# A change to a kernel

A Trainium2 kernel in raw Bass. Each change is traced through the code before it is run; then its result is given, and at the end why.

## The inputs

From the reference program:

~~~python
kernel_name = 'mk_perceiver_d1_seqx_r8_f3d151'
~~~

The reference program's inputs, by name, type and shape:

~~~text
x: float32 [32, 32, 256]
ctx_512: float32 [32, 257, 64]
L0_xattn_Wq: float32 [2048, 256]
L0_xattn_w_kc_q: float32 [16, 128, 192]
L0_xattn_w_kc_kv: float32 [16, 128, 64]
L0_xattn_W_qr: float32 [16, 192, 64]
L0_xattn_W_kr: float32 [16, 64, 64]
L0_xattn_Wo: float32 [256, 2048]
L0_attn_wq_codes: float32 [256, 2048]
L0_attn_wq_scales: float32 [8, 2048]
L0_attn_bq: float32 [2048]
L0_attn_wk_codes: float32 [256, 2048]
L0_attn_wk_scales: float32 [8, 2048]
L0_attn_bk: float32 [2048]
L0_attn_wv_codes: float32 [256, 2048]
L0_attn_wv_scales: float32 [8, 2048]
L0_attn_bv: float32 [2048]
L0_attn_wo_codes: float32 [2048, 256]
L0_attn_wo_scales: float32 [64, 256]
L0_attn_bo: float32 [256]
L0_ffn_router_weight: float32 [64, 256]
L0_ffn_gate_up_proj: float32 [64, 256, 192]
L0_ffn_down_proj: float32 [64, 96, 256]
~~~

## The kernel

This version passes the check below. Parts that the changes do not touch are left out, as marked.

~~~python
import concourse.bass as bass
from concourse import mybir
from contextlib import ExitStack
B, S, D = 32, 32, 256
NL, DC, DQ, R = 257, 64, 192, 64
H, HD = 16, 128
F = H * HD
E, I, TOPK, CAP = 64, 96, 8, 128
P = 128
T = B * S // P
BT = P // S
DCH = D // P
HP = H // 2
ROWS = BT * H * S // P
RB = ROWS // BT
QC = DQ // 2
GH = 4
# ... lines 18 to 30 stand in the diff
NLINKS = 5 + 3 * NEWTON
XLINKS = NLINKS + 2 * BT
SLINKS = NLINKS + 5
RLINKS = 11
NB = 8
# ... lines 36 to 42 stand in the diff
        def sb(name, shape, dt=f32):
            return ctx.enter_context(nc.sbuf_tensor(name, shape, dt))
        def sem(name):
            return ctx.enter_context(nc.semaphore(name))
        bank = [ctx.enter_context(nc.psum_tensor(f"bank{n}", [P, 512], f32)) for n in range(8)]
# ... lines 48 to 50 left out
        before = sb("before", [P, P], bf16)
        ones16 = sb("ones16", [P, P], bf16)
# ... lines 53 to 67 stand in the diff
        C = sb("C", [P, BT, 3, DC])
        Ct = sb("Ct", [P, BT, 3, DC])
        Cr = sb("Cr", [P, BT, 3, 2, DC])
        KT = sb("KT", [P, 2, NL])
        h1 = sb("h1", [P, D])
        h1T = sb("h1T", [P, DCH, P])
        qT = sb("qT", [P, BT, HP, S])
        pr = sb("pr", [P, 2 * RB, NL])
# ... lines 76 to 79 left out
        On = sb("On", [P, 2, RB, DC])
# ... lines 81 to 89 stand in the diff
        space = sb("space", [P, SPACE])
        at = [0]
        def cut(n, parts=P):
            a = at[0]
            at[0] += n
            assert at[0] <= SPACE
            return space[0:parts, a:a + n]
        fWq = [cut(GH * D).rearrange("p (h d) -> p h d", h=GH) for _ in range(2)]
        fkq = [cut(GH * DQ).rearrange("p (h d) -> p h d", h=GH) for _ in range(2)]
        fqr = [cut(GH * 2 * R, QC).rearrange("p (h c d) -> p h c d", h=GH, c=2) for _ in range(2)]
        fkr = [cut(GH * R, DC).rearrange("p (h d) -> p h d", h=GH) for _ in range(2)]
        fkv = [cut(GH * DC).rearrange("p (h d) -> p h d", h=GH) for _ in range(2)]
        fWo = [cut(DCH * GH * HD).rearrange("p (c h d) -> p c h d", c=DCH, h=GH) for _ in range(2)]
# ... lines 103 to 108 left out
        fQ = cflat[:, 512:512 + GH * DC].rearrange("p (h d) -> p h d", h=GH)
        at[0] = 0
# ... lines 111 to 118 stand in the diff
        oh = cut(TOPK * E).rearrange("p (k e) -> p k e", k=TOPK)
        oh2 = cut(TOPK * E).rearrange("p (k e) -> p k e", k=TOPK)
        diag = sb("diag", [P, H, P])
        h2 = sb("h2", [P, D])
        h3 = sb("h3", [P, D])
        st2 = sb("st2", [P, 6])
        mv2 = sb("mv2", [P, 2])
        rs2 = sb("rs2", [P, 2])
# ... lines 127 to 131 left out
        topi = sb("topi", [P, TOPK], u32)
        topf = sb("topf", [P, TOPK])
        ntop = sb("ntop", [P, 1])
        etop = sb("etop", [P, TOPK])
        esum = sb("esum", [P, 1])
        einv = sb("einv", [P, 1])
        mask = sb("mask", [P, E], bf16)
        count = sb("count", [P, E], bf16)
        sv = sb("sv", [P, E])
        sv2 = sb("sv2", [P, E])
        slotf = sb("slotf", [P, TOPK])
        slot = sb("slot", [P, TOPK], u32)
        slots = sb("slots", [P, T, TOPK], u32)
        wts = sb("wts", [P, T, TOPK])
# ... lines 146 to 153 stand in the diff
        hh = Wf[0:I, 2816:3072].rearrange("p (n t) -> p n t", n=2)
        ye = Wf[:, 3072:4096].rearrange("p (n d) -> p n d", n=4)
        got = Wf[:, 4096:8192].rearrange("p (n k d) -> p n k d", n=2, k=TOPK)
        gslot = sb("gslot", [P, 2, TOPK], u32)
# ... lines 158 to 164 stand in the diff
        got_in = [sem("gathered0"), sem("gathered1")]
# ... lines 166 to 172 stand in the diff
        xf = [sem("x_filled0"), sem("x_filled1")]
        xd = [sem("x_drained0"), sem("x_drained1")]
        x_link, r_link, n_link, sT_ready, h1_ready, rope_link, roped, scored, maxed, expd, transposed, pt_ready, summed, last_ready, on_ready = (
            sem(n) for n in ("x_link", "r_link", "n_link", "sT_ready", "h1_ready", "rope_link", "roped", "scored", "maxed", "expd", "transposed",
# ... lines 177 to 184 stand in the diff
        gs_ready, y_link, y_ready = (sem(n) for n in ("gather_slots_ready", "y_link", "y_ready"))
        passed = sem("passed")
        def alone(e):
            e.sem_inc(passed, 1)
        block = ctx.enter_context(nc.Block())
        XBANK = (bank[4], bank[5])
        SBANK = (bank[6], bank[7])
        def xpos(name, i, more=1):
# ... lines 193 to 245 stand in the diff
            def load_rows(ex, n):
                e.dma_start(xe[:, n], XE[bass.ds(ex * CAP, CAP), :]).then_inc(xe_in[n], 16)
# ... lines 248 to 265 left out
        def _(e):
            links = [0]
            def link(ins):
                links[0] += 1
                ins.then_inc(pool_link, 1)
                e.wait_ge(pool_link, links[0])
            link(e.memset(ident[:, :], 0.0))
            e.affine_select(out=ident[:, :], in_=ident[:, :], compare_op=ALU.not_equal, fill=1.0, base=0,
                            pattern=[[-1, P]], channel_multiplier=1).then_inc(consts, 1)
# ... lines 275 to 281 stand in the diff
            e.wait_ge(tab_in, 16 * 2)
            def rope(i):
                e.wait_ge(ctx_ld, i * 48 + 48)
                half = DC // 2
# ... lines 286 to 298 left out
            def last_rows(i, b):
# ... lines 300 to 303 left out
                    e.wait_ge(xf[1], i * (len(XS) // 2))
                e.tensor_tensor(On[:, b % 2], Cr[:, b, 2, 0, :].unsqueeze(1).to_broadcast([P, RB, DC]),
                                pr[:, RB * (b % 2):RB * (b % 2) + RB, NL - 1:NL].to_broadcast([P, RB, DC]),
                                ALU.mult).then_inc(last_ready, 1)
            def scatter(j):
                e.wait_ge(slot_ready, j + 1)
                alone(e)
                for k in range(TOPK):
                    e.indirect_dma_start(XE[:, :], bass.IndirectOffsetOnAxis(ap=slot[:, k:k + 1], axis=0), h3[:, :], None,
# ... lines 313 to 328 stand in the diff
                for b in range(BT):
                    last_rows(i, b)
                    if b == 0 and m is not None:
                        scatter(m)
            tile(1, None)
            with e.Fori(1, T - 1) as j:
                tile(j + 1, j - 1)
            scatter(T - 2)
            scatter(T - 1)
            with e.Fori(0, E // NB) as j:
                for n in range(NB):
                    e.wait_ge(e_ye, j * NB + n + 1)
                    alone(e)
                    e.dma_start(YE[bass.ds(j * (NB * CAP) + n * CAP, CAP), :], ye[:, n % 4]).then_inc(ye_out[n % 4], 16)
# ... lines 343 to 353 left out
        def _(e):
# ... lines 355 to 357 left out
            with nc.allow_non_contiguous_dma(reason="biases of 2048 elements"):
# ... lines 359 to 365 stand in the diff
                    e.wait_ge(f_t, g + 1)
                    for p in range(2):
                        e.copy(fkqT[:, 2 * p:2 * p + 2], bank[p][0:QC, :].rearrange("p (h c d) -> p h c d", h=2, c=2)).then_inc(f_ta, 1)
# ... lines 369 to 375 stand in the diff
            def x_use(name, i):
                bk_, need = xpos(name, i)
                src = XBANK[bk_]
                e.wait_ge(xf[bk_], need)
                if name == "hT":
                    dst, s = h1T[:, :, :], src[:, 0:D].rearrange("p (c t) -> p c t", c=DCH)
# ... lines 382 to 399 left out
            def copy_row(i, r):
# ... lines 401 to 403 left out
                e.copy(pT[:, r % 2], bank[2][:, 0:2 * P].rearrange("p (c t) -> p c t", c=2)).then_inc(pt_ready, 1)
# ... lines 405 to 420 stand in the diff
                elif name == "log":
                    e.wait_ge(top_ready, j + 1)
                    e.activation(etop[:, :], top[:, :], ACT.Exp, bias=ntop[:, :], accum_out=esum[:, :]).then_inc(e_ready, 1)
# ... lines 424 to 427 left out
            def tile(i, j, m):
# ... lines 429 to 431 left out
                def uses(names):
# ... lines 433 to 439 stand in the diff
                            exp_row(i, r)
                        if 1 <= r <= ROWS:
                            copy_row(i, r - 1)
                        for name in X_AT.get(r, ()):
# ... lines 444 to 451 stand in the diff
            tile(1, 0, None)
# ... lines 453 to 467 left out
                experts(j, False)
# ... lines 469 to 476 stand in the diff
            LINKS = {"x": (x_link, XLINKS), "s": (s_link, SLINKS), "r": (r_link, RLINKS), "n": (n_link, 0)}
            def link(ins, which, base):
                done[which] = done.get(which, 0) + 1
                s, n = LINKS[which]
                ins.then_inc(s, 1)
                e.wait_ge(s, base * n + done[which])
            def root(var, y, t, which, base):
# ... lines 484 to 486 left out
                for _ in range(NEWTON):
                    link(e.tensor_tensor(t, y, y, ALU.mult), which, base)
# ... lines 489 to 501 stand in the diff
                    g = j * 2 + half
                    e.wait_ge(f_t, g + 1)
                    for p in range(2):
                        e.tensor_copy(fqrT[:, 2 * p:2 * p + 2], bank[2 + p][0:R, 0:4 * QC].rearrange("p (h c d) -> p h c d", h=2, c=2)).then_inc(f_td, 1)
                    e.tensor_copy(fkrT, bank[4][0:R, 0:GH * DC].rearrange("p (h d) -> p h d", h=GH)).then_inc(f_td, 1)
                    e.wait_ge(f_g, g + 1)
# ... lines 508 to 514 stand in the diff
                alone(e)
                link(e.bn_stats(st[:, :], src), which, base)
                alone(e)
                link(e.bn_aggr(mv[:, :], st[:, :]), which, base)
                root(mv[:, 1:2], rs[:, 0:1], rs[:, 1:2], which, base)
                e.tensor_scalar(dst[:, :], src, mv[:, 0:1], rs[:, 0:1], ALU.subtract, ALU.mult).then_inc(ready, 1)
# ... lines 521 to 540 left out
            def softmax_sum(j):
                e.wait_ge(s_expd, j + 1)
                link(e.tensor_reduce(ssum[:, :], sS, AX.X, ALU.add), "s", j)
                link(e.reciprocal(sinv[:, :], ssum[:, :]), "s", j)
# ... lines 545 to 547 left out
            def s_use(name, j):
                bk_, need = spos(name, j)
                src = SBANK[bk_]
# ... lines 551 to 558 stand in the diff
                    link(e.tensor_reduce(smax[:, :], s3, AX.X, ALU.max), "s", j)
# ... lines 560 to 573 stand in the diff
                    e.wait_ge(sd[bk_], need + FREE)
                    alone(e)
# ... lines 576 to 611 stand in the diff
                            max_row(i, r)
                        if r % RB == 1 and r > RB:
# ... lines 614 to 635 stand in the diff
            tile(None, T - 1, T - 2)
# ... lines 637 to 654 left out
            def combine(t, n, m):
                e.wait_ge(got_in[n], m * (16 * TOPK) + 16 * TOPK)
                acc = X[:, bass.ds(t, 1), :].rearrange("p o d -> p (o d)")
                for k in range(TOPK):
                    ins = e.scalar_tensor_tensor(acc, got[:, n, k], wts[:, bass.ds(t, 1), k:k + 1].rearrange("p o k -> p (o k)"),
# ... lines 660 to 673 left out
        @block.tensor
# ... lines 675 to 681 stand in the diff
            ins.then_inc(rw_t, 1)
            e.wait_ge(rwT_ready, 1)
            with e.Fori(0, GROUPS // 2) as j:
                for half in range(2):
# ... lines 686 to 713 left out
                    for h in range(GH):
                        for c in range(DCH):
                            ins = e.matmul(bank[2][:, c * 256 + h * DC:c * 256 + (h + 1) * DC], fWq[half][:, h, c * P:(c + 1) * P], fQ[:, h, :], start=True, stop=True)
# ... lines 717 to 722 stand in the diff
                e.wait_ge(xd[bk_], need - 1 + FREE)
# ... lines 724 to 772 left out
                ins.then_inc(summed, 1)
# ... lines 774 to 780 stand in the diff
                    for c in range(DCH):
                        ins = e.transpose(dst[:, c * P:(c + 1) * P], src[:, c * P:(c + 1) * P], ident[:, :])
                elif name[0] in "qk":
                    wait_pos(e, sd, spos("hT", j))
# ... lines 785 to 792 stand in the diff
                        for q in range(4):
                            qs = slice(32 * q, 32 * q + 32)
# ... lines 795 to 812 stand in the diff
                        ins = e.matmul(dst[:, 0:E], h3T[:, k, :], rwT[:, k, :], start=k == 0, stop=k == DCH - 1)
                elif name == "pos":
# ... lines 815 to 821 stand in the diff
                e.sem_inc(sf[bk_], 1)
                e.sem_inc(sd[bk_], 1)
            def tile(i, j, m):
                def uses(names):
                    for name in names:
                        if j is None and m is None:
                            continue
                        t = m if name in ROUTER else j
# ... lines 830 to 842 stand in the diff
                            score_row(i, r)
# ... lines 844 to 847 left out
                        for name in X_AT.get(r, ()):
# ... lines 849 to 860 stand in the diff
            with e.Fori(1, T - 1) as j:
# ... lines 862 to 929 left out
~~~

## The check

Each version is built for the chip and then run in the instruction-level simulator with its race detector on. The run must end, and the outputs must be finite and agree with the reference within bounds. A version can fail by a data race, a semaphore race, a deadlock, NaN or inf, wrong values, a read of memory that it has not written, or a refusal by the build. The simulator fills memory that was never written with NaN and refuses most reads of bytes that still belong to an earlier tile.

## Change 1, to the kernel above

~~~diff
--- before.py
+++ after.py
@@ -18,13 +18,13 @@
 GROUPS = H // GH
 NOSLOT = E * CAP
 XS = ["hT", "qa", "qb", "kt0", "kt1", "cT0", "kt2", "cT1", "kt3", "cT2", "cT3", "out"]
-SS = ["hT", "q0", "rT", "q1", "log", "q2", "q3", "k0", "pos", "k1", "k2", "k3", "sc", "v0", "v1", "v2", "v3",
+SS = ["hT", "q0", "q1", "q2", "q3", "k0", "k1", "rT", "k2", "k3", "sc", "log", "v0", "v1", "v2", "pos", "v3",
       "pv0", "pv1", "pv2", "pv3", "wo"]
 ROUTER = ("rT", "log", "pos")
-AHEAD = ["hT", "q0", "rT", "q1", "log"]
-BEHIND = {0: ["q2"], 1: ["q3"], 2: ["k0", "pos"], 3: ["k1"], 4: ["k2"], 5: ["k3"], 6: ["sc"], 7: ["v0"], 8: ["v1"],
-          9: ["v2"], 10: ["v3"], 12: ["pv0"], 14: ["pv1"], 17: ["pv2"], 18: ["pv3"], 19: ["wo"]}
-assert AHEAD + sum(BEHIND.values(), []) == SS
+BEHIND = {0: ["hT"], 1: ["q0", "q1"], 2: ["q2", "q3"], 3: ["k0", "k1"], 4: ["rT", "k2", "k3"], 5: ["sc", "log"],
+          6: ["v0"], 7: ["v1"], 8: ["v2"], 9: ["pos", "v3"], 11: ["pv0"], 12: ["pv1"], 13: ["pv2"], 14: ["pv3"],
+          15: ["wo0"], 16: ["wo1"], 17: ["wo2"], 18: ["wo3"]}
+WS = 16.0
 X_AT = {2: ["kt1"], 6: ["cT0", "kt2"], 10: ["cT1", "kt3"], 14: ["cT2"], 18: ["cT3"], 19: ["out"]}
 STEPS = ROWS + 4
 NEWTON = 3
@@ -36,7 +36,7 @@
 FREE = 1
 def build(nc, x, ctx_in, Wq, kcq, kckv, Wqr, Wkr, Wo_x, codes, scales, bq, bk, bv, bo, rw, gup, dnp,
           rope_cos, rope_sin, out):
-    f32, bf16, u32 = mybir.dt.float32, mybir.dt.bfloat16, mybir.dt.uint32
+    f32, bf16, f16, u32 = mybir.dt.float32, mybir.dt.bfloat16, mybir.dt.float16, mybir.dt.uint32
     ALU, ACT, AX = mybir.AluOpType, mybir.ActivationFunctionType, mybir.AxisListType
     ctx = ExitStack()
     with ctx:
@@ -53,15 +53,16 @@
         iota_i = sb("iota_i", [P, E], mybir.dt.int32)
         iota_e = sb("iota_e", [P, E])
         slot0 = sb("slot0", [P, E])
-        X = sb("X", [P, T, D])
+        X = sb("X", [P, T + 1, D])
         M = sb("M", [P, DCH, H * DC])
         N = sb("N", [P, HP, D])
-        W = sb("W", [P, 8, 2048])
+        Wh = sb("Wh", [P, 8, 2048], f16)
+        Wl = sb("Wl", [P, 8, 2048], f16)
         bqk = sb("bqk", [P, 2, H])
         bvT = sb("bvT", [P, H])
-        bo_row = sb("bo_row", [1, D])
+        bvh = sb("bvh", [P, H], f16)
+        bvl = sb("bvl", [P, H], f16)
         obias = sb("obias", [P, D])
-        onerow = sb("onerow", [1, P])
         rwT = sb("rwT", [P, DCH, E])
         cosT = sb("cosT", [P, 3, DC])
         sinT = sb("sinT", [P, 3, DC])
@@ -81,9 +82,9 @@
         cT = sb("cT", [P, HP, P])
         st1 = sb("st1", [P, 6])
         mv1 = sb("mv1", [P, 2])
-        st0 = sb("st0", [P, T, 6])
-        mv0 = sb("mv0", [P, T, 2])
-        rs0 = sb("rs0", [P, 2, T])
+        st0 = sb("st0", [P, T + 1, 6])
+        mv0 = sb("mv0", [P, T + 1, 2])
+        rs0 = sb("rs0", [P, 2, T + 1])
         rs1 = sb("rs1", [P, 2])
         rwr = h1[0:E, :]
         SPACE = 4 * 2048 + 2 * 256 + 2 * 512 + 2 * 512
@@ -111,8 +112,8 @@
         qS = cut(H * P).rearrange("p (h t) -> p h t", h=H)
         kS = cut(H * P).rearrange("p (h t) -> p h t", h=H)
         V = cut(F)
-        oT = cut(H * P).rearrange("p (h t) -> p h t", h=H)
-        h2T = cut(DCH * P).rearrange("p (c t) -> p c t", c=DCH)
+        oTh, oTl = (cut(H * P // 2).bitcast(f16).rearrange("p (h t) -> p h t", h=H) for _ in range(2))
+        h2h, h2l = (cut(DCH * P // 2).bitcast(f16).rearrange("p (c t) -> p c t", c=DCH) for _ in range(2))
         h3T = cut(DCH * P).rearrange("p (c t) -> p c t", c=DCH)
         sS = cut(H * S).rearrange("p (h t) -> p h t", h=H)
         sT = cut(H * S).rearrange("p (h t) -> p h t", h=H)
@@ -146,8 +147,10 @@
         ring = sb("ring", [P, NB * (DCH * 2 * I + D)])
         gu = ring[:, 0:NB * DCH * 2 * I].rearrange("p (n c f) -> p n c f", n=NB, c=DCH)
         dn = ring[0:I, NB * DCH * 2 * I:].rearrange("p (n d) -> p n d", n=NB)
-        scl = ring[:, 0:4096].rearrange("p (n f) -> p n f", n=2)
-        Wf = W[:, :, :].rearrange("p u f -> p (u f)")
+        parts = [t.rearrange("p (n f) -> p n f", n=2) for t in (
+            ring[:, 0:2048], ring[:, 2048:4096], pr[:, :, :].rearrange("p a b -> p (a b)")[:, 0:2048],
+            diag[:, :, :].rearrange("p a b -> p (a b)"))]
+        Wf = Wh[:, :, :].rearrange("p u f -> p (u f)").bitcast(f32)
         xe = Wf[:, 0:2048].rearrange("p (n d) -> p n d", n=NB)
         xeT = Wf[:, 2048:2560].rearrange("p (n c t) -> p n c t", n=2, c=DCH)
         sg = Wf[0:I, 2560:2816].rearrange("p (n t) -> p n t", n=2)
@@ -158,7 +161,7 @@
         x_in, tab_in, rw_in, bias_in, ctx_ld, zero_out = (sem(n) for n in (
             "x_in", "tables_in", "router_in", "biases_in", "context_in", "zero_out"))
         fold_in = [sem("fold_in0"), sem("fold_in1")]
-        w_in = [sem("w_in0"), sem("w_in1")]
+        w_in = [sem(f"w_in{n}") for n in range(4)]
         ew_in = [sem(f"expert_weights_in{n}") for n in range(NB)]
         xe_in = [sem(f"expert_rows_in{n}") for n in range(NB)]
         ye_out = [sem(f"expert_out{n}") for n in range(4)]
@@ -166,7 +169,8 @@
         scat, h3_free, stored = sem("scattered"), sem("h3_free"), sem("stored")
         consts, iotas, zeroed, pool_link, rw_t, rwT_ready, ob_mm, ob_ready, w_done = (sem(n) for n in (
             "consts", "iotas", "zeroed", "pool_link", "router_transposed", "rwT_ready", "obias_summed",
-            "obias_ready", "w_dequantised"))
+            "obias_ready", "w_done"))
+        w_mul, w_high, bv_split = sem("w_dequantised"), sem("w_high"), sem("bv_split")
         f_t, f_ta, f_td, f_g, f_gd, f_n, f_na, f_q, f_qd, f_m, f_md = (sem(n) for n in (
             "f_transposed", "f_act_copied", "f_dve_copied", "f_G", "f_G_copied", "f_N", "f_N_copied",
             "f_Q", "f_Q_copied", "f_M", "f_M_copied"))
@@ -177,8 +181,8 @@
                              "pt_ready", "summed", "last_ready", "on_ready"))
         sf = [sem("s_filled0"), sem("s_filled1")]
         sd = [sem("s_drained0"), sem("s_drained1")]
-        s_link, h2_ready, shifted, s_expd, diag_ready, h3_ready, top_ready, e_ready, mask_ready, slot_ready = (
-            sem(n) for n in ("s_link", "h2_ready", "shifted", "s_expd", "diag_ready", "h3_ready", "top_ready",
+        s_high, s_link, h2_ready, shifted, s_expd, diag_ready, h3_ready, top_ready, e_ready, mask_ready, slot_ready = (
+            sem(n) for n in ("s_high", "s_link", "h2_ready", "shifted", "s_expd", "diag_ready", "h3_ready", "top_ready",
                              "e_ready", "mask_ready", "slot_ready"))
         e_t, e_tc, e_gu, e_silu, e_h, e_dn, e_ye = (sem(n) for n in (
             "e_transposed", "e_xT_ready", "e_gate_up", "e_silu", "e_hidden", "e_down", "e_out_ready"))
@@ -193,53 +197,63 @@
             n = XS.index(name)
             return n % 2, i * (len(XS) // 2) + n // 2 + more
         def spos(name, j, more=1):
-            n = SS.index(name)
+            n = SS.index(name[:2] if name[:2] == "wo" else name)
             if name in ROUTER:
                 j = j + 1
             return n % 2, j * (len(SS) // 2) + n // 2 + more
         def wait_pos(e, sems, pos):
             e.wait_ge(sems[pos[0]], pos[1] + (FREE if sems in (xd, sd) else 0))
+        def part_of(w, g, n):
+            return w[:, :, :].rearrange("p u (a f) -> p (u a) f", a=2)[:, bass.ds(g * 4 + n, 1), :].rearrange("p o f -> p (o f)")
         @block.sync
         def _(e):
-            e.dma_start(X[:, :, :], x.rearrange("(t p) d -> p t d", p=P)).then_inc(x_in, 16)
-            e.sem_inc(f_m, FREE)
-            with e.Fori(0, GROUPS // 2) as j:
-                for half in range(2):
-                    g = j * 2 + half
-                    e.wait_ge(f_m, j * 2 + FREE)
-                    hs = bass.ds(g * GH, GH)
-                    fs = bass.ds(g * (GH * HD), GH * HD)
-                    for c in range(DCH):
-                        e.dma_start(fWo[half][:, c], Wo_x[c * P:(c + 1) * P, fs].rearrange("p (h k) -> p h k", h=GH)).then_inc(fold_in[half], 16)
-                        e.dma_start(fqr[half][:, :, c], Wqr[hs, c * QC:(c + 1) * QC, :].rearrange("h q r -> q h r")).then_inc(fold_in[half], 16)
-                    e.dma_start(fkq[half], kcq[hs].rearrange("h k q -> k h q")).then_inc(fold_in[half], 16)
-                    e.dma_start(fkr[half], Wkr[hs].rearrange("h d r -> d h r")).then_inc(fold_in[half], 16)
-                    e.dma_start(fWq[half], Wq[fs, :].rearrange("(h k) d -> k h d", h=GH)).then_inc(fold_in[half], 16)
-                    e.dma_start(fkv[half], kckv[hs].rearrange("h k d -> k h d")).then_inc(fold_in[half], 16)
+            e.dma_start(X[:, 0:T, :], x.rearrange("(t p) d -> p t d", p=P)).then_inc(x_in, 16)
+            def load_fold(g):
+                half = g % 2
+                if g >= 2:
+                    e.wait_ge(f_m, g - 1)
+                hs = slice(g * GH, g * GH + GH)
+                fs = slice(g * GH * HD, (g + 1) * GH * HD)
+                for c in range(DCH):
+                    e.dma_start(fWo[half][:, c], Wo_x[c * P:(c + 1) * P, fs].rearrange("p (h k) -> p h k", h=GH)).then_inc(fold_in[half], 16)
+                    e.dma_start(fqr[half][:, :, c], Wqr[hs, c * QC:(c + 1) * QC, :].rearrange("h q r -> q h r")).then_inc(fold_in[half], 16)
+                e.dma_start(fkq[half], kcq[hs].rearrange("h k q -> k h q")).then_inc(fold_in[half], 16)
+                e.dma_start(fkr[half], Wkr[hs].rearrange("h d r -> d h r")).then_inc(fold_in[half], 16)
+                e.dma_start(fWq[half], Wq[fs, :].rearrange("(h k) d -> k h d", h=GH)).then_inc(fold_in[half], 16)
+                e.dma_start(fkv[half], kckv[hs].rearrange("h k d -> k h d")).then_inc(fold_in[half], 16)
+            def load_part(u):
+                if u >= 4:
+                    e.wait_ge(w_done, u - 3)
+                w, c, o = u // 4, u % 4 // 2, 1024 * (u % 2)
+                to = parts[u % 4]
+                if w < 3:
+                    e.dma_start(to[:, 0], codes[w][c * P:(c + 1) * P, o:o + 1024]).then_inc(w_in[u % 4], 16)
+                    for q in range(4):
+                        e.dma_start(to[32 * q:32 * q + 32, 1],
+                                    scales[w][4 * c + q:4 * c + q + 1, o:o + 1024].to_broadcast([32, 1024])).then_inc(w_in[u % 4], 16)
+                else:
+                    hs = slice(4 * (u % 4), 4 * (u % 4) + 4)
+                    e.dma_start(to[:, 0].rearrange("p (h d) -> p h d", h=4),
+                                codes[w].rearrange("(h p) d -> p h d", p=P)[:, hs]).then_inc(w_in[u % 4], 16)
+                    for q in range(4):
+                        e.dma_start(to[32 * q:32 * q + 32, 1].rearrange("p (h d) -> p h d", h=4),
+                                    scales[w].rearrange("(h q) d -> q h d", q=4)[q:q + 1, hs].to_broadcast([32, 4, D])
+                                    ).then_inc(w_in[u % 4], 16)
             def load_context(i):
                 bs = bass.ds(i * BT, BT)
                 for c in range(2):
                     e.dma_start(C[:, :, c, :], ctx_in[bs, c * P:(c + 1) * P, :].rearrange("b p d -> p b d")).then_inc(ctx_ld, 16)
                 e.dma_start(C[:, :, 2, :], ctx_in[bs, 2 * P, :].unsqueeze(0).to_broadcast([P, BT, DC])).then_inc(ctx_ld, 16)
+            load_fold(0)
             load_context(0)
+            load_fold(1)
             for u in range(8):
-                if u >= 2:
-                    e.wait_ge(w_done, u - 1)
-                w, c = u // 2, u % 2
-                if w < 3:
-                    e.dma_start(W[:, u], codes[w][c * P:(c + 1) * P, :]).then_inc(w_in[u % 2], 16)
-                    for q in range(4):
-                        e.dma_start(scl[32 * q:32 * q + 32, u % 2],
-                                    scales[w][4 * c + q:4 * c + q + 1, :].to_broadcast([32, F])).then_inc(w_in[u % 2], 16)
-                else:
-                    hs = slice(8 * c, 8 * c + 8)
-                    e.dma_start(W[:, u].rearrange("p (h d) -> p h d", h=8),
-                                codes[w].rearrange("(h p) d -> p h d", p=P)[:, hs]).then_inc(w_in[u % 2], 16)
-                    for q in range(4):
-                        e.dma_start(scl[32 * q:32 * q + 32, u % 2].rearrange("p (h d) -> p h d", h=8),
-                                    scales[w].rearrange("(h q) d -> q h d", q=4)[q:q + 1, hs].to_broadcast([32, 8, D])
-                                    ).then_inc(w_in[u % 2], 16)
-            e.wait_ge(w_done, 8)
+                load_part(u)
+            load_fold(2)
+            load_fold(3)
+            for u in range(8, 16):
+                load_part(u)
+            e.wait_ge(w_done, 16)
             def load_expert(ex, n):
                 e.dma_start(gu[:, n], gup[bass.ds(ex, 1)].rearrange("o (c p) f -> p (o c) f", p=P)).then_inc(ew_in[n], 16)
                 e.dma_start(dn[:, n], dnp[bass.ds(ex, 1)].rearrange("o i d -> i (o d)")).then_inc(ew_in[n], 16)
@@ -275,7 +289,6 @@
             link(e.memset(ones16[:, :], 1.0))
             e.affine_select(out=before[:, :], in_=ones16[:, :], compare_op=ALU.is_gt, fill=0.0, base=0,
                             pattern=[[1, P]], channel_multiplier=-1).then_inc(consts, 1)
-            e.memset(onerow[:, :], 1.0).then_inc(consts, 1)
             link(e.iota(iota_i[:, :], pattern=[[1, E]], base=0, channel_multiplier=0))
             link(e.tensor_copy(iota_e[:, :], iota_i[:, :]))
             e.tensor_scalar(slot0[:, :], iota_e[:, :], float(CAP), float(-NOSLOT), ALU.mult, ALU.add).then_inc(iotas, 1)
@@ -313,16 +326,13 @@
                                          bounds_check=E * CAP - 1, oob_is_err=False).then_inc(scat, 16)
                 e.wait_ge(scat, j * (16 * TOPK) + 16 * TOPK)
                 e.sem_inc(h3_free, 1)
-            def dequantise(u):
-                e.wait_ge(w_in[u % 2], 80 * (u // 2 + 1))
-                e.tensor_tensor(W[:, u], W[:, u], scl[:, u % 2], ALU.mult).then_inc(w_done, 1)
             rope(0)
-            for u in range(4):
-                dequantise(u)
+            with e.Fori(0, 4) as g:
+                for n in range(4):
+                    e.wait_ge(w_high, g * 4 + n + 1)
+                    e.tensor_tensor(part_of(Wl, g, n), parts[n][:, 0], part_of(Wh, g, n), ALU.subtract).then_inc(w_done, 1)
             for b in range(BT):
                 last_rows(0, b)
-            for u in range(4, 8):
-                dequantise(u)
             e.wait_ge(zero_out, 32)
             def tile(i, m):
                 rope(i)
@@ -359,7 +369,7 @@
                 for n, bias in enumerate((bq, bk)):
                     e.dma_start(bqk[:, n, :], bias.rearrange("(h p) -> p h", p=P)).then_inc(bias_in, 16)
                 e.dma_start(bvT[:, :], bv.rearrange("(h p) -> p h", p=P)).then_inc(bias_in, 16)
-            e.dma_start(bo_row[:, :], bo.unsqueeze(0)).then_inc(bias_in, 16)
+            e.dma_start(obias[:, :], bo.unsqueeze(0).to_broadcast([P, D])).then_inc(bias_in, 16)
             with e.Fori(0, GROUPS // 2) as j:
                 for half in range(2):
                     g = j * 2 + half
@@ -369,7 +379,10 @@
                         e.copy(fWoT[:, 2 * p:2 * p + 2], bank[5 + p][:, :].rearrange("p (h d) -> p h d", h=2)).then_inc(f_ta, 1)
                     e.wait_ge(f_n, g + 1)
                     e.copy(N[:, bass.ds(g * 2, 2), :], bank[0][:, :].rearrange("p (c d) -> p c d", c=2)).then_inc(f_na, 1)
-            e.wait_ge(zeroed, 1)
+                    for n in range(4):
+                        e.wait_ge(w_mul, g * 4 + n + 1)
+                        e.copy(part_of(Wh, g, n), parts[n][:, 0]).then_inc(w_high, 1)
+            e.wait_ge(zeroed, 3)
             e.dma_start(XE.rearrange("(p a) d -> p (a d)", p=P).rearrange("p (a n) -> p a n", a=8),
                         diag[:, :, :].rearrange("p h t -> p (h t)").unsqueeze(1).to_broadcast([P, 8, H * P])).then_inc(zero_out, 16)
             e.dma_start(YE[E * CAP:E * CAP + 1, :], diag[0:1, 0:2, :].rearrange("p h t -> p (h t)")).then_inc(zero_out, 16)
@@ -405,16 +418,19 @@
             def s_use(name, j):
                 bk_, need = spos(name, j)
                 src = SBANK[bk_]
-                if name in ("hT", "rT"):
+                if name == "rT":
                     e.wait_ge(sf[bk_], need)
-                    e.copy(h2T if name == "hT" else h3T, src[:, 0:D].rearrange("p (c t) -> p c t", c=DCH)).then_inc(sd[bk_], 1)
+                    e.copy(h3T, src[:, 0:D].rearrange("p (c t) -> p c t", c=DCH)).then_inc(sd[bk_], 1)
+                elif name == "hT":
+                    e.wait_ge(sf[bk_], need)
+                    e.copy(h2h, src[:, 0:D].rearrange("p (c t) -> p c t", c=DCH)).then_inc(s_high, 1)
                 elif name[0] == "v":
                     e.wait_ge(sf[bk_], need)
-                    e.copy(V[:, 512 * int(name[1]):512 * int(name[1]) + 512], src[:, :]).then_inc(sd[bk_], 1)
+                    e.mul(V[:, 512 * int(name[1]):512 * int(name[1]) + 512], src[:, :], 1.0 / WS).then_inc(sd[bk_], 1)
                 elif name[:2] == "pv":
                     e.wait_ge(sf[bk_], need)
                     g = int(name[2])
-                    e.copy(oT[:, 4 * g:4 * g + 4, :], src[:, :].rearrange("p (h t) -> p h t", h=4)).then_inc(sd[bk_], 1)
+                    e.copy(oTh[:, 4 * g:4 * g + 4, :], src[:, :].rearrange("p (h t) -> p h t", h=4)).then_inc(s_high, 1)
                 elif name == "sc":
                     e.wait_ge(shifted, j + 1)
                     e.activation(sS, sS, ACT.Exp, scale=float(HD) ** -0.5).then_inc(s_expd, 1)
@@ -433,7 +449,6 @@
                     for name in names:
                         if (m if name in ROUTER else j) is not None:
                             s_use(name, m if name in ROUTER else j)
-                uses(AHEAD)
                 for r in range(STEPS):
                     if i is not None:
                         if r < ROWS:
@@ -444,8 +459,8 @@
                             if name != "out":
                                 x_use(name, i)
                     uses(BEHIND.get(r, ()))
-                    if j is not None and r in (9, 10):
-                        for q in (0, 1) if r == 9 else (2, 3):
+                    if j is not None and r in (8, 9):
+                        for q in (0, 1) if r == 8 else (2, 3):
                             spread(j, q)
             tile(0, None, None)
             e.wait_ge(zero_out, 32)
@@ -469,8 +484,8 @@
             experts(E // NB - 1, True)
         @block.vector
         def _(e):
-            e.memset(diag[:, :, :], 0.0).then_inc(zeroed, 1)
             e.memset(count[:, :], 0.0).then_inc(zeroed, 1)
+            e.memset(X[:, T, :], 0.0).then_inc(zeroed, 1)
             e.wait_ge(rw_t, 1)
             e.tensor_copy(rwT[:, :, :], bank[7][:, 0:DCH * E].rearrange("p (c n) -> p c n", c=DCH)).then_inc(rwT_ready, 1)
             done = {}
@@ -489,13 +504,14 @@
                     link(e.scalar_tensor_tensor(t, t, -0.5, var, ALU.mult, ALU.mult), which, base)
                     link(e.scalar_tensor_tensor(y, t, 1.5, y, ALU.add, ALU.mult), which, base)
             e.wait_ge(x_in, 16)
-            for t in range(T):
+            e.wait_ge(zeroed, 2)
+            for t in range(T + 1):
                 e.bn_stats(st0[:, t, :], X[:, t, :]).then_inc(n_link, 1)
-            e.wait_ge(n_link, T)
-            for t in range(T):
+            e.wait_ge(n_link, T + 1)
+            for t in range(T + 1):
                 e.bn_aggr(mv0[:, t, :], st0[:, t, :]).then_inc(n_link, 1)
-            e.wait_ge(n_link, 2 * T)
-            done["n"] = 2 * T
+            e.wait_ge(n_link, 2 * T + 2)
+            done["n"] = 2 * T + 2
             root(mv0[:, :, 1], rs0[:, 0, :], rs0[:, 1, :], "n", 0)
             with e.Fori(0, GROUPS // 2) as j:
                 for half in range(2):
@@ -508,7 +524,10 @@
                     e.tensor_copy(fG, bank[7][0:QC, :].rearrange("p (h c d) -> p h c d", h=GH, c=2)).then_inc(f_gd, 1)
                     e.wait_ge(f_q, g + 1)
                     e.tensor_copy(fQ, bank[1][:, 0:GH * DC].rearrange("p (h d) -> p h d", h=GH)).then_inc(f_qd, 1)
-                    e.wait_ge(f_m, g + 1 + FREE)
+                    for n in range(4):
+                        e.wait_ge(w_in[n], g * 80 + 80)
+                        e.scalar_tensor_tensor(parts[n][:, 0], parts[n][:, 0], WS, parts[n][:, 1], ALU.mult, ALU.mult).then_inc(w_mul, 1)
+                    e.wait_ge(f_m, g + 1)
                     e.tensor_copy(M[:, :, bass.ds(g * (GH * DC), GH * DC)], bank[2][:, :].rearrange("p (c n) -> p c n", c=DCH)).then_inc(f_md, 1)
             def norm(dst, t, which, base, st, mv, rs, ready):
                 src = X[:, bass.ds(t, 1), :].rearrange("p o d -> p (o d)")
@@ -551,8 +570,8 @@
                 if name[0] in "qk":
                     e.wait_ge(sf[bk_], need)
                     g, w = int(name[1]), int(name[0] == "k")
-                    e.tensor_tensor((qS, kS)[w][:, 4 * g:4 * g + 4, :], src[:, :].rearrange("p (h t) -> p h t", h=4),
-                                    bqk[:, w, 4 * g:4 * g + 4].unsqueeze(2).to_broadcast([P, 4, P]), ALU.add).then_inc(sd[bk_], 1)
+                    e.scalar_tensor_tensor((qS, kS)[w][:, 4 * g:4 * g + 4, :], src[:, :].rearrange("p (h t) -> p h t", h=4), 1.0 / WS,
+                                           bqk[:, w, 4 * g:4 * g + 4].unsqueeze(2).to_broadcast([P, 4, P]), ALU.mult, ALU.add).then_inc(sd[bk_], 1)
                 elif name == "sc":
                     e.wait_ge(sf[bk_], need)
                     s3 = src[:, :].rearrange("p (h t) -> p h t", h=H)
@@ -560,14 +579,14 @@
                     e.tensor_tensor(sS, s3, smax[:, :].unsqueeze(2).to_broadcast([P, H, S]), ALU.subtract).then_inc(sd[bk_], 1)
                     e.wait_ge(sd[bk_], need + FREE)
                     e.nop().then_inc(shifted, 1)
-                elif name == "wo":
-                    e.wait_ge(sf[bk_], need)
-                    src2 = X[:, bass.ds(j, 1), :].rearrange("p o d -> p (o d)")
-                    e.tensor_tensor(src2, src2, src[:, 0:D], ALU.add).then_inc(sd[bk_], 1)
-                    e.wait_ge(sd[bk_], need + FREE)
-                    link(e.tensor_tensor(src2, src2, obias[:, :], ALU.add), "s", j)
-                    e.wait_ge(h3_free, j + FREE)
-                    norm(h3, j, "s", j, st2, mv2, rs2, h3_ready)
+                elif name == "hT":
+                    e.wait_ge(s_high, j * 5 + 1)
+                    e.tensor_tensor(h2l, src[:, 0:D].rearrange("p (c t) -> p c t", c=DCH), h2h, ALU.subtract).then_inc(sd[bk_], 1)
+                elif name[:2] == "pv":
+                    g = int(name[2])
+                    e.wait_ge(s_high, j * 5 + g + 2)
+                    e.tensor_tensor(oTl[:, 4 * g:4 * g + 4, :], src[:, :].rearrange("p (h t) -> p h t", h=4),
+                                    oTh[:, 4 * g:4 * g + 4, :], ALU.subtract).then_inc(sd[bk_], 1)
                 elif name == "log":
                     e.wait_ge(sf[bk_], need)
                     e.tensor_copy(lg[:, :], src[:, 0:E]).then_inc(sd[bk_], 1)
@@ -576,36 +595,48 @@
                     link(e.max(top[:, :], lg[:, :]), "r", j)
                     e.tensor_scalar(ntop[:, :], top[:, 0:1], -1.0, None, ALU.mult).then_inc(top_ready, 1)
                     link(e.max_index(topi[:, :], top[:, :], lg[:, :]), "r", j)
-                    link(e.tensor_copy(topf[:, :], topi[:, :]), "r", j)
-                    link(e.tensor_tensor(oh, iota_e[:, :].unsqueeze(1).to_broadcast([P, TOPK, E]),
-                                         topf[:, :].unsqueeze(2).to_broadcast([P, TOPK, E]), ALU.is_equal), "r", j)
-                    with nc.allow_low_precision(reason="zeros and ones"):
-                        e.tensor_reduce(mask[:, :], oh.rearrange("p k e -> p e k"), AX.X, ALU.add).then_inc(mask_ready, 1)
-                    e.wait_ge(mask_ready, j + 1)
-                    e.wait_ge(e_ready, j + 1)
-                    link(e.reciprocal(einv[:, :], esum[:, :]), "r", j)
-                    link(e.tensor_scalar(wts[:, bass.ds(j, 1), :].rearrange("p o k -> p (o k)"), etop[:, :], einv[:, :], None, ALU.mult), "r", j)
                 elif name == "pos":
                     e.wait_ge(sf[bk_], need)
                     link(e.tensor_tensor(sv[:, :], src[:, 0:E], slot0[:, :], ALU.add), "r", j)
                     e.scalar_tensor_tensor(sv2[:, :], src[:, 0:E], float(CAP), sv[:, :], ALU.is_lt, ALU.mult).then_inc(sd[bk_], 1)
                     e.wait_ge(sd[bk_], need + FREE)
                     link(e.tensor_tensor(count[:, :], count[:, :], mask[:, :], ALU.add), "r", j)
-                    link(e.tensor_tensor(oh2, oh, sv2[:, :].unsqueeze(1).to_broadcast([P, TOPK, E]), ALU.mult), "r", j)
-                    link(e.tensor_reduce(slotf[:, :], oh2, AX.X, ALU.add), "r", j)
-                    link(e.tensor_scalar(slots[:, bass.ds(j, 1), :].rearrange("p o k -> p (o k)"), slotf[:, :], float(NOSLOT), None, ALU.add), "r", j)
-                    e.tensor_scalar(slot[:, :], slotf[:, :], float(NOSLOT), None, ALU.add).then_inc(slot_ready, 1)
+            def chosen(j):
+                link(e.tensor_copy(topf[:, :], topi[:, :]), "r", j)
+                link(e.tensor_tensor(oh, iota_e[:, :].unsqueeze(1).to_broadcast([P, TOPK, E]),
+                                     topf[:, :].unsqueeze(2).to_broadcast([P, TOPK, E]), ALU.is_equal), "r", j)
+                with nc.allow_low_precision(reason="zeros and ones"):
+                    e.tensor_reduce(mask[:, :], oh.rearrange("p k e -> p e k"), AX.X, ALU.add).then_inc(mask_ready, 1)
+                e.wait_ge(mask_ready, j + 1)
+            def weigh(j):
+                e.wait_ge(e_ready, j + 1)
+                link(e.reciprocal(einv[:, :], esum[:, :]), "r", j)
+                link(e.tensor_scalar(wts[:, bass.ds(j, 1), :].rearrange("p o k -> p (o k)"), etop[:, :], einv[:, :], None, ALU.mult), "r", j)
+            def place(j):
+                link(e.tensor_tensor(oh2, oh, sv2[:, :].unsqueeze(1).to_broadcast([P, TOPK, E]), ALU.mult), "r", j)
+                link(e.tensor_reduce(slotf[:, :], oh2, AX.X, ALU.add), "r", j)
+                link(e.tensor_scalar(slots[:, bass.ds(j, 1), :].rearrange("p o k -> p (o k)"), slotf[:, :], float(NOSLOT), None, ALU.add), "r", j)
+                e.tensor_scalar(slot[:, :], slotf[:, :], float(NOSLOT), None, ALU.add).then_inc(slot_ready, 1)
+            def self_out(j):
+                bk_, need = spos("wo", j)
+                src = SBANK[bk_]
+                e.wait_ge(sf[bk_], need)
+                src2 = X[:, bass.ds(j, 1), :].rearrange("p o d -> p (o d)")
+                e.scalar_tensor_tensor(src2, src[:, 0:D], 1.0 / WS, src2, ALU.mult, ALU.add).then_inc(sd[bk_], 1)
+                e.wait_ge(sd[bk_], need + FREE)
+                link(e.tensor_tensor(src2, src2, obias[:, :], ALU.add), "s", j)
+                e.wait_ge(h3_free, j + FREE)
+                norm(h3, j, "s", j, st2, mv2, rs2, h3_ready)
+            def next_h1(i):
+                e.tensor_scalar(h1[:, :], X[:, bass.ds(i, 1), :].rearrange("p o d -> p (o d)"),
+                                mv0[:, bass.ds(i, 1), 0:1].rearrange("p o d -> p (o d)"), rs0[:, 0, bass.ds(i, 1)],
+                                ALU.subtract, ALU.mult).then_inc(h1_ready, 1)
             def tile(i, j, m):
                 done.clear()
-                if i is not None:
-                    e.tensor_scalar(h1[:, :], X[:, bass.ds(i, 1), :].rearrange("p o d -> p (o d)"),
-                                    mv0[:, bass.ds(i, 1), 0:1].rearrange("p o d -> p (o d)"), rs0[:, 0, bass.ds(i, 1)],
-                                    ALU.subtract, ALU.mult).then_inc(h1_ready, 1)
                 def uses(names):
                     for name in names:
                         if (m if name in ROUTER else j) is not None:
                             s_use(name, m if name in ROUTER else j)
-                uses(AHEAD)
                 for r in range(STEPS):
                     if i is not None:
                         if r < ROWS:
@@ -614,22 +645,37 @@
                             normalise(i, r // RB - 1)
                         if "out" in X_AT.get(r, ()):
                             x_out(i)
+                        if r == 10:
+                            next_h1(i + 1)
                     uses(BEHIND.get(r, ()))
+                    if j is not None and r == 6:
+                        softmax_sum(j)
                     if j is not None and r == 7:
-                        softmax_sum(j)
-                    if j is not None and r == 8:
                         softmax_end(j)
+                    if m is not None and r == 7:
+                        chosen(m)
+                    if m is not None and r == 8:
+                        weigh(m)
+                    if m is not None and r == 10:
+                        place(m)
+                if j is not None:
+                    self_out(j)
                 assert i is None or done["x"] == XLINKS, done
                 assert j is None or done["s"] == SLINKS, done
                 assert m is None or done["r"] == RLINKS, done
             e.sem_inc(h3_free, FREE)
             e.wait_ge(iotas, 1)
-            e.wait_ge(zeroed, 2)
+            e.wait_ge(w_done, 16)
+            e.memset(diag[:, :, :], 0.0).then_inc(zeroed, 1)
+            e.wait_ge(bias_in, 64)
+            e.tensor_copy(bvh[:, :], bvT[:, :]).then_inc(bv_split, 1)
+            e.wait_ge(bv_split, 1)
+            e.tensor_tensor(bvl[:, :], bvT[:, :], bvh[:, :], ALU.subtract).then_inc(bv_split, 1)
+            next_h1(0)
             tile(0, None, None)
             e.wait_ge(ob_mm, 1)
-            e.tensor_copy(obias[:, :], bank[7][:, 0:D]).then_inc(ob_ready, 1)
+            e.scalar_tensor_tensor(obias[:, :], bank[7][:, 0:D], 1.0 / WS, obias[:, :], ALU.mult, ALU.add).then_inc(ob_ready, 1)
             e.wait_ge(ob_ready, 1)
-            e.wait_ge(bias_in, 64)
             tile(1, 0, None)
             with e.Fori(1, T - 1) as j:
                 tile(j + 1, j, j - 1)
@@ -675,7 +721,7 @@
         def _(e):
             for s in (f_na, f_md, xd[0], xd[1], sd[0], sd[1]):
                 e.sem_inc(s, FREE)
-            e.wait_ge(consts, 3)
+            e.wait_ge(consts, 2)
             e.wait_ge(rw_in, 16)
             for c in range(DCH):
                 ins = e.transpose(bank[7][:, c * E:(c + 1) * E], rwr[:, c * P:(c + 1) * P], ident[0:E, 0:E])
@@ -717,6 +763,12 @@
                     ins.then_inc(f_m, 1)
             e.wait_ge(f_md, GROUPS + FREE)
             e.wait_ge(f_na, GROUPS + FREE)
+            def split(dst, terms, first=True, last=True):
+                for n, (ah, al, bh, bl) in enumerate(terms):
+                    e.matmul(dst, ah, bh, start=first and n == 0, stop=False)
+                    e.matmul(dst, ah, bl, start=False, stop=False)
+                    ins = e.matmul(dst, al, bh, start=False, stop=last and n == len(terms) - 1)
+                return ins
             def x_use(name, i):
                 bk_, need = xpos(name, i)
                 dst = XBANK[bk_]
@@ -774,7 +826,8 @@
             def s_use(name, j):
                 bk_, need = spos(name, j)
                 dst = SBANK[bk_]
-                e.wait_ge(sd[bk_], need - 1 + FREE)
+                if name not in ("wo1", "wo2", "wo3"):
+                    e.wait_ge(sd[bk_], need - 1 + FREE)
                 if name in ("hT", "rT"):
                     e.wait_ge(h2_ready if name == "hT" else h3_ready, j + 1)
                     src = h2 if name == "hT" else h3
@@ -785,8 +838,8 @@
                     w = 2 * (name[0] == "k")
                     for n in range(4):
                         h = 4 * int(name[1]) + n
-                        for k in range(DCH):
-                            ins = e.matmul(dst[:, n * P:(n + 1) * P], W[:, w + k, h * HD:(h + 1) * HD], h2T[:, k, :], start=k == 0, stop=k == DCH - 1)
+                        ins = split(dst[:, n * P:(n + 1) * P], [(Wh[:, w + k, h * HD:(h + 1) * HD], Wl[:, w + k, h * HD:(h + 1) * HD],
+                                                                 h2h[:, k, :], h2l[:, k, :]) for k in range(DCH)])
                 elif name == "sc":
                     wait_pos(e, sd, spos("k3", j))
                     for h in range(H):
@@ -795,18 +848,21 @@
                             ins = e.matmul(dst[qs, h * S:(h + 1) * S], qS[:, h, qs], kS[:, h, qs], start=True, stop=True, tile_position=(0, 32 * q))
                 elif name[0] == "v":
                     o = 512 * int(name[1])
-                    for k in range(DCH):
-                        ins = e.matmul(dst[:, :], h2T[:, k, :], W[:, 4 + k, o:o + 512], start=k == 0, stop=k == DCH - 1)
+                    ins = split(dst[:, :], [(h2h[:, k, :], h2l[:, k, :], Wh[:, 4 + k, o:o + 512], Wl[:, 4 + k, o:o + 512])
+                                            for k in range(DCH)])
                 elif name[:2] == "pv":
                     e.wait_ge(diag_ready, j * 4 + 4)
                     wait_pos(e, sd, spos("v3", j))
                     for n in range(4):
                         h = 4 * int(name[2]) + n
                         ins = e.matmul(dst[:, n * P:(n + 1) * P], V[:, h * HD:(h + 1) * HD], diag[:, h, :], start=True, stop=True)
-                elif name == "wo":
-                    wait_pos(e, sd, spos("pv3", j))
-                    for h in range(H):
-                        ins = e.matmul(dst[:, 0:D], oT[:, h, :], W[:, 6 + h // 8, (h % 8) * D:(h % 8 + 1) * D], start=h == 0, stop=h == H - 1)
+                elif name[:2] == "wo":
+                    if name == "wo0":
+                        wait_pos(e, sd, spos("pv3", j))
+                    a = 4 * int(name[2])
+                    ins = split(dst[:, 0:D], [(oTh[:, h, :], oTl[:, h, :], Wh[:, 6 + h // 8, (h % 8) * D:(h % 8 + 1) * D],
+                                               Wl[:, 6 + h // 8, (h % 8) * D:(h % 8 + 1) * D]) for h in range(a, a + 4)],
+                                first=a == 0, last=a == 12)
                 elif name == "log":
                     wait_pos(e, sd, spos("rT", j))
                     for k in range(DCH):
@@ -815,7 +871,8 @@
                     e.wait_ge(mask_ready, j + 1)
                     e.matmul(dst[:, 0:E], before[:, :], mask[:, :], start=True, stop=False)
                     ins = e.matmul(dst[:, 0:E], ones16[:, :], count[:, :], start=False, stop=True)
-                ins.then_inc(sf[bk_], 1)
+                if name not in ("wo0", "wo1", "wo2"):
+                    ins.then_inc(sf[bk_], 1)
             def skip(name, j):
                 bk_, need = spos(name, j)
                 e.wait_ge(sd[bk_], need - 1 + FREE)
@@ -830,13 +887,13 @@
                         if t is not None:
                             s_use(name, t)
                         elif j is None:
-                            skip(name, m + 1)
+                            if name not in ("wo0", "wo1", "wo2"):
+                                skip(name, m + 1)
                         else:
                             skip(name, j - 1)
                 if i is not None:
                     for name in ("hT", "qa", "qb", "kt0"):
                         x_use(name, i)
-                uses(AHEAD)
                 for r in range(STEPS):
                     if i is not None:
                         if r < ROWS:
@@ -849,12 +906,11 @@
                             x_use(name, i)
                     uses(BEHIND.get(r, ()))
             tile(0, None, None)
-            e.wait_ge(w_done, 8)
-            e.wait_ge(bias_in, 64)
-            e.matmul(bank[7][:, 0:D], onerow[:, :], bo_row[:, :], start=True, stop=False)
-            for h in range(H):
-                ins = e.matmul(bank[7][:, 0:D], bvT[:, h:h + 1].to_broadcast([P, P]), W[:, 6 + h // 8, (h % 8) * D:(h % 8 + 1) * D],
-                               start=False, stop=h == H - 1)
+            e.wait_ge(w_done, 16)
+            e.wait_ge(bv_split, 2)
+            ins = split(bank[7][:, 0:D], [(bvh[:, h:h + 1].to_broadcast([P, P]), bvl[:, h:h + 1].to_broadcast([P, P]),
+                                           Wh[:, 6 + h // 8, (h % 8) * D:(h % 8 + 1) * D],
+                                           Wl[:, 6 + h // 8, (h % 8) * D:(h % 8 + 1) * D]) for h in range(H)])
             ins.then_inc(ob_mm, 1)
             e.wait_ge(ob_ready, 1)
             tile(1, 0, None)
~~~

### Trace

1. Hunks in order.
 - Schedule: `SS` reordered, `AHEAD` gone, `BEHIND` re-timed with `wo0..wo3`, `WS = 16`.
 - `X`, `st0`, `mv0`, `rs0` get a ninth entry. `W` becomes fp16 `Wh`/`Wl`. `bvh`/`bvl` are added; `bo_row` and `onerow` are removed.
 - `oTh/oTl` and `h2h/h2l` replace `oT` and `h2T`. `parts` covers ring, `pr` and `diag`; `Wf` becomes a bitcast of `Wh`.
 - Semaphores: four `w_in`, plus `w_mul`, `w_high`, `bv_split`, `s_high`.
 - Sync: `load_fold`/`load_part`. Pool: a subtract loop. Scalar: high halves, `zeroed` 3. Vector: WS multiply, `next_h1`, `self_out`, `chosen/weigh/place`. Tensor: `split`, `consts` 2, obias.

2. Space. `W` was 64 KiB; `Wh` and `Wl` are 32 KiB each. `X` adds 1024 B, the norm statistics about 40 B, and `bvh`/`bvl` 64 B. Removed are 1024 + 512 B. The total does not grow. The cuts keep their size: 2 × 1024 words for `oT`, 2 × 128 for `h2`. `Wf` now has 8192 fp32 columns and `got` ends exactly at 8192. `pr` has 2·4·257 = 2056 columns, enough for 2048.

3. Can the weight pipeline deadlock? Sync issues fold 0, context, fold 1, then parts 0..3 freely. Parts 4..7 wait `w_done` 1..4. Group 0 on Vector waits `w_in[n]` 80 (5 DMAs × 16) after `f_q`, then increments `w_mul`. Scalar copies after `f_n` and increments `w_high`. Pool subtracts after rope(0), which needs only the context and tables in the printed lines. So `w_done` reaches 4. `load_fold(2)` waits `f_m` 1 and `load_fold(3)` waits `f_m` 2. Group 1 needs only fold 1 and parts 4..7, all issued by then. Parts 8..15 wait `w_done` 5..12, given by groups 1 and 2. No cycle.

4. Is fold buffer 0 refilled too early, now that group 2 waits for only one group? `ins.then_inc(f_m, 1)` closes the printed Tensor loop body, and matmuls complete in order, so group 0's reads are over. The old `sem_inc(f_m, FREE)` is gone, and both printed waits dropped FREE: `f_m, g - 1` for g = 2 is 1, and Vector uses `g + 1`.

5. Part reuse and placement. Part u+4 waits for `w_done` u+1, the completion of the Pool subtract. That subtract waited for `w_high`, which waited for `w_mul`, so all three readers precede it. Each `w_in[n]` has one part in flight. `part_of` index u means row u//2, half u%2: u = 13 gives row 6, second half, heads 4..7, as `hs` says.

6. Are the borrowed buffers touched early? `load_expert` follows `w_done` 16. Vector clears `diag` after `w_done` 16 and makes `zeroed` 3 (count, X row, diag). Scalar waits 3 before the XE DMA and before tile 0, so `pr` is safe as well. Pool's `last_rows(0, b)` follows its own loop. `zeroed` 2 before the statistics covers the ninth row of `X`.

7. Biases. `bias_in` reaches 64 from four DMAs: two for `bqk`, one `bvT`, one `obias`. Vector waits for it before splitting. Bank 7 is scaled by 1/16 and bo is added. Q and K are scaled before their bias, V and wo are scaled too, and the powers of two are exact. The omitted product al·bl is near 2^-22 of the result. `consts` has two printed increments left.

8. `spos` positions. Indices are rT 7, log 11, pos 15, wo 21; `BEHIND` flattened gives the same order. All `wo` pieces map to index 21 in bank 7. Only `wo0` waits `sd`, only `wo3` increments `sf`, and the skip path skips three pieces. `first=a == 0` and `last=a == 12` give one start and one stop. Does anything clear bank 7 between steps 15 and 18? No s use lies there, x uses take banks 4 and 5, and the printed pT copy reads bank 2. The score-row banks are not fully printed.

9. Do Scalar and Vector read one PSUM bank at once? For hT, Scalar's copy increments `s_high`, and Vector waits `j*5+1` before its subtract. For pv g it waits `j*5+g+2`; five increments per tile match. Vector increments `sd` last, so Tensor's `wait_pos(e, sd, spos("hT", j))` covers both halves. `wo0` waits pv3's drain (bank 6) and pv2's (bank 7), which cover all of `oTh/oTl`. The next tile's overwrite follows a fill that Tensor issued after its old reads.

10. Order across engines. Step 4: rT, drained by Scalar. Step 5: sc and log. `top_ready` comes from Vector step 5, while Scalar waits at step 5. `softmax_sum` at 6 needs the step 5 exp. `softmax_end` is at 7 and `spread` at 8 and 9, and pv0 at 11 waits `diag_ready`. `chosen` at 7 gives `mask_ready` before pos at 9, and `place` is at 10. Every wait points to an earlier or equal step.

11. `self_out(j)` waits `h3_free` j+1, so scatter j-1 must be done. Its slots came at step 10 of the same Vector tile, and Pool's scatter(j-1) follows `last_rows(i, 0)`, whose rows are finished. For j = 0 the initial FREE serves. `slot` is rewritten by place(m) only after self_out(m) saw scatter m-1. Router links: 2 + 2 + 2 + 2 + 3 = 11, equal to `RLINKS`.

12. `next_h1(i + 1)` at step 10: `h1` was transposed by Tensor before the scores that Vector has already consumed. For i = 7 it reads `X[:, 8]`, inside nine entries. Could the zero row give inf? The root's starting lines 484 to 486 are left out. Newton from a bounded start stays finite; an extreme start might overflow, and the resulting h1 would have no reader. This stays open as a small risk.

13. Operand rules. Pool touches only SBUF. The new PSUM outputs, those of `split`, come from matmul alone, with fp16 × fp16 inputs. `bvh` broadcast is a step-0 stationary operand over 128 columns. Vector's `self_out` has one PSUM input. The fp16 writes all go to SBUF.

14. `got` now overlays V and wo weights and `xe` overlays Q weights. Expert rows exist only after the scatter of the last tile, which follows its wo. The exact wait before the `xe` load is left out.

15. Weighing: no printed line yields a fault. The riskiest new access is the Vector read of the bank that Scalar also reads, closed by `e.wait_ge(s_high, j * 5 + 1)`. The zero row's root and the left-out full uses of `X` remain unseen. The forecast is a pass.

Verdict before the run: it passes the check (chance of passing: 79 in 100).

### Result

The version deadlocked.

~~~text
DeadlockException: Deadlock detected!
simulate(): machine quiescent with 16 timeline(s) still parked — deadlock:
  Core 0: PL waits for DVE, DVE waits for PL.
  The program has branches, so an instruction said to be still to come may never run.
  Core 0: PL is stuck at I-604 (EventSemaphore, just before kernel.py:325): slot_ready (Sem193) is 0 and must be >= 1. DVE I-2233 (TensorScalarPtr, kernel.py:619) would add 1, but comes 24 instructions after I-2172, where DVE is stuck; 2 more instructions would add to it.
  Core 0: DVE is stuck at I-2172 (TensorTensor, kernel.py:547): last_ready (Sem177) is 9 and must be >= 10. PL I-602 (TensorTensor, kernel.py:318) adds 1 on each pass of its loop, and PL is stuck in that loop at I-604; 3 more instructions would add to it.
  Core 0: SP is stuck at I-5543 (FusedRegOps, just before kernel.py:245): roped (Sem170) is 6 and must be >= 8. PL I-589 (TensorTensor, kernel.py:310) adds 1 on each pass of its loop, and
~~~

## Trying a fix

Pool is parked in `scatter(m)` with `slot_ready` 0, needing 1; Vector is parked with `last_ready` 9, needing 10. Tiles 0 and 1 gave 2·4 increments, and `last_rows(2, 0)` the ninth. The tenth belongs to `last_rows(2, 1)`, which Pool issues only after `scatter(0)`, because of `if b == 0`. With `RB` 4, Vector calls `normalise(2, 1)` at r = 9, likely the wait at I-2172, before `place(0)` at r = 10, the source of `slot_ready`. The change set this off by moving `pos` from step 2 to 9 and `place` to 10. The SP line, cut in print, waits on Pool too. A repair must issue `last_rows(i, 1)` before the scatter. `place` cannot move ahead of `pos`, so Pool's order is the place. `normalise(i, 2)` comes at r = 13, after `place`, so no later row group repeats the slip.

~~~diff
--- before.py
+++ after.py
@@ -339,5 +339,5 @@
                 for b in range(BT):
                     last_rows(i, b)
-                    if b == 0 and m is not None:
+                    if b == 1 and m is not None:
                         scatter(m)
             tile(1, None)
~~~

`last_rows(i, 1)` now supplies the count that Vector needs at r = 9; `place(m)` follows at r = 10 and releases the scatter, and `last_rows(i, 2)` comes before Vector's need at r = 13. `self_out` at the end of the tile still finds `h3_free` raised. Counts and space are unchanged. The remaining risk is a fault in the later tiles, the expert phase or the numerics, which the deadlock hid, and left-out waits in `last_rows`. Chance of passing: 80 in 100.

The patched version passed the check.

The run confirms that moving the scatter behind `last_rows(i, 1)` breaks the cycle and that no second fault shows in the check; the patched version was not run on a chip. It cures the fault. `last_rows(i, 2)` still stands behind the wait on `scat`. By the printed lines, the scatter could also follow `last_rows(i, 2)`; this was not run.

The sentence that a repair must issue `last_rows(i, 1)` before the scatter was too strict. By the printed lines, bringing `chosen`, `pos` and `place` forward, so that `place` comes before r = 9, would break the same cycle; this was not run either. The message itself gives the two waits. That the wait for `last_ready` stands in `normalise`, whose body is left out, is read from its count.

## Why change 1 failed

The rule comes from the code and the message: two in-order streams each wait for a later instruction of the other. Before the change, `2: ["k0", "pos"]` put the slot computation ahead of any `normalise` of the tile, so Pool's early scatter was safe. A chip would hang too, since the Trainium skill's page on debugging hangs names unsatisfiable semaphore waits as a cause (not run).

The trace in hindsight. Step 10 drew a false conclusion, and step 11 stopped short of the question that decides. Step 10 closed with "Every wait points to an earlier or equal step", but it listed only the Scalar, Vector and Tensor steps and left Pool out. Pool has no r steps; its place is set by b.

Step 11 held both halves of the cycle: "Its slots came at step 10" and "Pool's scatter(j-1) follows `last_rows(i, 0)`, whose rows are finished". It assumed that finished rows made the scatter safe, and never asked which later Pool row Vector needs before step 10. Writing `normalise(i, r // RB - 1)` out by r, beside Pool's order by b, answers that. Step 3 searched for a deadlock only in the weight pipeline. Step 15's "no printed line yields a fault" was false for the same reason as step 10.

To carry over. When a schedule change moves a producer later in one engine's stream, list what that engine must wait for before the new place, and check that none of it sits, directly or through a third engine, behind the consumer's wait in the other engine's stream. Include engines whose loop uses another index.
